# A change to a kernel

A Trainium2 kernel in raw Bass. Each change is traced through the code before it is run; then its result is given, and at the end why.

## The inputs

From the reference program:

~~~python
kernel_name = 'mk_adaln_ffn_d2_seqx_r8_7c649d'
~~~

The reference program's inputs, by name, type and shape:

~~~text
x: float32 [64, 32, 512]
cond_512: float32 [64, 64]
L0_cond_weights: float32 [4, 32, 32, 3]
L0_cond_biases: float32 [4, 32]
L0_cond_mod_w: float32 [4, 32, 64]
L0_cond_mod_b: float32 [4, 32]
L0_ffn_gate_w: float32 [16, 512]
L0_ffn_bias: float32 [16]
L0_ffn_Wg: float32 [16, 256, 512]
L0_ffn_Wu: float32 [16, 256, 512]
L0_ffn_Wd: float32 [16, 512, 256]
L0_ffn_Sg: float32 [256, 512]
L0_ffn_Su: float32 [256, 512]
L0_ffn_Sd: float32 [512, 256]
L1_cond_weights: float32 [4, 32, 32, 3]
L1_cond_biases: float32 [4, 32]
L1_cond_mod_w: float32 [4, 32, 64]
L1_cond_mod_b: float32 [4, 32]
L1_ffn_W_base: float32 [512, 512]
L1_ffn_b_base: float32 [512]
L1_ffn_W_gate: float32 [8, 512]
L1_ffn_A: float32 [8, 16, 512]
L1_ffn_B: float32 [8, 512, 16]
~~~

## The kernel

This version passes the check below. Parts that the changes do not touch are left out, as marked.

~~~python
import numpy as np
from contextlib import ExitStack
import concourse.bass as bass
import concourse.mybir as mybir
P = 128
B, C, L = 64, 32, 512
SPG = P // C
NG = B * C // P
STYLE, LAYERS, TAPS = 64, 4, 3
NTAP = 17
HC = L // P
E0, TOP0, I0 = 16, 4, 256
IC = I0 // P
E1, R1, TOP1 = 8, 16, 2
GU = 2 * I0
PACK = HC * (L + E1 + E1 * R1) + L
DOWN = HC * GU
NPACK = 1 + E0 + 1
TILES = NG * TOP0 + E0
CAP = NG * P
SPARE = E0 * CAP
ROWS = SPARE + E0 * P
PADDED = L + 2
CONV_SCALE = 1.0 / float(np.sqrt(C * TAPS ** 2))
EPS = 1e-8
BLUR = 0.125
C_ID, C_TRI, C_ONE = 0, P, 2 * P
C_E = 3 * P
C_T = C_E + E0
C_P = C_T + TILES
C_SP = C_P + 1
C_FIRST = C_SP + E0
C_END = C_FIRST + E0
def build(nc, a, out):
    F, R, I, U = mybir.dt.float32, mybir.dt.float32r, mybir.dt.int32, mybir.dt.uint32
    ALU, ACT, AX = mybir.AluOpType, mybir.ActivationFunctionType, mybir.AxisListType
    ADD, SUB, MUL = ALU.add, ALU.subtract, ALU.mult
    ds = bass.ds
    ctx = ExitStack()
    with ctx:
        top = [nc.sbuf_base]
        def at(name, shape, dt, offset=None):
            size = int(np.prod(shape[1:])) * 4
            if offset is None:
                offset = (top[0] + 31) // 32 * 32
                top[0] = offset + size
            return nc.alloc_sbuf_tensor_at(name, shape, dt, offset=offset), offset
        def new(name, shape, dt=F):
            return at(name, shape, dt)[0]
# ... lines 50 to 54 left out
        SLOT = 2 * PACK
# ... lines 56 to 80 left out
        dtmp = new("dtmp", [P, 2, LAYERS, NG])
# ... lines 82 to 84 left out
        gateF = new("gateF", [P, HC, E0])
        gateT = new("gateT", [P, 2, HC, E0], R)
        gbias = new("gbias", [P, E0])
        tg = new("tg", [P, 2, E0])
# ... lines 89 to 99 left out
        before = new("before", [P, E0])
# ... lines 101 to 116 left out
        nil = new("nil", [P, 1])
        warm = new("warm", [P, 2])
        o = in34_end
        craw, cf, cu, csq = [], [], [], []
# ... lines 121 to 136 left out
        bank = [ctx.enter_context(nc.psum_tensor(f"bank{k}", [P, 512], F)) for k in range(8)]
        xtok = nc.dram_tensor("token_x", (NG * P, L), F).ap()
        ytok = nc.dram_tensor("token_y", (NG * P, L), F).ap()
        xs = nc.dram_tensor("sorted_x", (ROWS, L), F).ap()
        ys = nc.dram_tensor("tile_y", (TILES * P, L), F).ap()
        x1d = nc.dram_tensor("x1_rows", (NG * P, L), F).ap()
        LAST = 4
        RANK = P
        HT = 2 * P
        def place(package):
            return (package + 2) % 3
        def hold(eng, semaphore, count):
            eng.wait_ge(semaphore, count)
            eng.nop(nofuse=True)
        def sem(name):
            return ctx.enter_context(nc.semaphore(name))
        s_setup_in = [sem(f"setup_in{k}") for k in range(3)]
        s_const = sem("const_in")
# ... lines 155 to 158 left out
        s_sq = sem("style_squares")
        s_dsum = sem("demod_sums")
        s_dvar = sem("demod_var")
        s_root = sem("demod_root")
        s_scales = sem("scales_ready")
        s_taps = [sem(f"taps_ready{c}") for c in range(2)]
        s_pads = sem("pads_zeroed")
# ... lines 166 to 191 left out
        s_zero = sem("zero_rows")
# ... lines 193 to 225 left out
        NB = NG // 2
        BANKS = 12
        CREDIT = 2
        def body_loop(eng, body, first=0):
            with eng.Fori(first, NB - 1) as i:
                body(i, False)
            body(NB - 1, True)
        def nothing(k):
            pass
        def staggered(eng, body, late):
            body(0, False, nothing)
            with eng.Fori(1, NB - 1) as i:
                body(i, False, late(i - 1))
            body(NB - 1, True, late(NB - 2))
        @block.sync
        def _(sp):
            sp.dma_start(con[:, :], a["consts"]).then_inc(s_const, 16)
            sp.dma_start(styl[:, :], a["style_t"]).then_inc(s_setup_in[0], 16)
            sp.dma_start(modT[:, :, :, :, :], a["mod_t"]).then_inc(s_setup_in[0], 16)
            sp.dma_start(vec[:, :, :, :], a["vecs"]).then_inc(s_setup_in[0], 16)
            sp.dma_start(craw[0][:, :, :], a["conv0"]).then_inc(s_setup_in[1], 16)
            sp.dma_start(craw[1][:, :, :], a["conv1"]).then_inc(s_setup_in[2], 16)
            sp.dma_start(gateF[:, :, :], a["gate_t"]).then_inc(s_const, 16)
            sp.dma_start(gbias[:, :], a["gate_bias"]).then_inc(s_const, 16)
            sp.dma_start(bb[:, :], a["base_bias"]).then_inc(s_const, 16)
            for g in range(2):
                sp.dma_start(xrow[:, g, :], a["x"][g]).then_inc(s_x[0][g], 16)
            for u in range(2):
                sp.sem_inc(s_saved[u], 16)
            def chain0(i, last):
                if not last:
                    for u in range(2):
                        sp.wait_ge(s_val[0], BANKS * i + 1 + u)
                        sp.dma_start(xrow[:, u, :], a["x"][ds(2 * i + 2 + u, 1), :, :].rearrange("a p l -> p (a l)"))\
                          .then_inc(s_x[0][u], 16)
                for u in range(2):
                    sp.wait_ge(s_crow[0], 2 * i + u + 1)
                    sp.dma_start(xtok[ds((2 * i + u) * P, P), :], crow[:, u, :]).then_inc(s_saved[u], 16)
            with sp.Fori(0, NB - 1) as i:
                chain0(i, False)
            def load(h, u, src, row, free=True):
                if free:
                    sp.wait_ge(s_txt, 2 * h + u - 1)
                sp.dma_start(tin[:, u, :], src[ds(row, P), :]).then_inc(s_tx[u], 16)
# ... lines 270 to 282 left out
            def block_of(t):
                return sp.value_load(tab[0:1, 1, ds(t, 1)], min_val=0, max_val=SPARE - P)
# ... lines 285 to 290 left out
            def load1(g, u):
                sp.dma_start(xrow[:, u, :], a["x"][ds(g, 1), :, :].rearrange("a p l -> p (a l)"))\
                  .then_inc(s_x[1][u], 16)
                sp.dma_start(gath[:, u, TOP0, :], ytok[ds(g * P, P), :]).then_inc(s_gsh[u], 16)
            def keep_x1(g, u):
                sp.wait_ge(s_comb, g + 1)
                sp.dma_start(x1d[ds(g * P, P), :], xrow[:, u, :]).then_inc(s_x1s[u], 16)
# ... lines 298 to 303 left out
            def residual(i):
                for u in range(2):
                    hold(sp, s_x1s[u], 16 * i + 16)
                    sp.wait_ge(s_fin, 2 * i + u + 1)
                    sp.dma_start(res[:, u, :], x1d[ds((2 * i + u) * P, P), :]).then_inc(s_res[u], 16)
            def store_out(i):
                for u in range(2):
                    sp.wait_ge(s_fin, 2 * i + u + 1 + CREDIT)
                    sp.dma_start(out[ds((2 * i + u) * P, P), :], yo[:, u, :]).then_inc(s_out[u], 16)
            def next_in(i):
                for u in range(2):
                    hold(sp, s_x1s[u], 16 * i + 16)
                    sp.wait_ge(s_val[1], BANKS * i + 1 + u)
                    load1(2 * i + 2 + u, u)
                for u in range(2):
                    keep_x1(2 * i + 2 + u, u)
# ... lines 320 to 327 left out
            for u in range(2):
                sp.wait_ge(s_out[u], 16 * (NB + 1))
        def chain_scalar(act, c):
            def body(i, last, late):
                k = 0
                for layer, u, h in ([(0, 0, 0), (0, 1, 0)] + [(1, u, h) for u in range(2) for h in range(2)]
                                    + [(2, u, h) for u in range(2) for h in range(2)]):
                    g = 2 * i + u
                    k += 1
                    b = bank[BANK_OF[layer][u][h]]
                    if (layer, u) == (2, 1):
                        act.wait_ge(s_pairs[c], 2 * i + 1)
                    else:
                        act.wait_ge(s_split[c], BANKS * i + k)
                    hold(act, s_conv[c], BANKS * i + k)
                    v = val[:, (k + 1) % 2, 1:L + 1]
                    s_, b_ = scl[:, c, layer, ds(g, 1)], bia[:, c, layer, ds(g, 1)]
                    if layer == 1:
                        one, rest = (0, slice(1, L)) if h == 0 else (L - 1, slice(0, L - 1))
                        act.activation(v[:, one:one + 1], b[:, one:one + 1], ACT.Identity, scale=s_,
                                       bias=edge[:, c, ds(g, 1)])
                        act.activation(v[:, rest], b[:, rest], ACT.Identity, scale=s_, bias=b_)\
                           .then_inc(s_val[c], 1)
                    else:
                        act.activation(v, b[:, :], ACT.Identity, scale=s_, bias=b_).then_inc(s_val[c], 1)
                    late(k)
                if not last:
                    for u in range(2):
                        k += 1
                        act.wait_ge(s_pairs[c], 2 * i + 2)
                        act.wait_ge(s_x[c][u], 16 * i + 32)
                        if c == 1:
                            act.wait_ge(s_comb, 2 * i + 3 + u)
                        act.activation(val[:, (k + 1) % 2, 1:L + 1], xrow[:, u, :], ACT.Copy,
                                       scale=mod_s[:, c, 0, ds(2 * i + 2 + u, 1)]).then_inc(s_val[c], 1)
                for u in range(2):
                    if c == 0:
                        act.wait_ge(s_saved[u], 16 * i + 16)
                    hold(act, s_conv[c], BANKS * i + 11 + u)
                    act.activation(crow[:, u, :], bank[BANK_OF[3][u][0]][:, :], ACT.Identity,
                                   scale=scl[:, c, 3, ds(2 * i + u, 1)], bias=vec[:, c, 1, 3:4])\
                       .then_inc(s_crow[c], 1)
            for u in range(2):
                act.wait_ge(s_x[c][u], 16)
                if c == 1:
                    act.wait_ge(s_comb, u + 1)
                act.activation(val[:, u, 1:L + 1], xrow[:, u, :], ACT.Copy, scale=mod_s[:, c, 0, u:u + 1])\
                   .then_inc(s_val[c], 1)
            return body
        def chain_xt_high(act, c, i):
            for u in range(2):
                act.wait_ge(s_xt[c], 2 * i + u + 1)
                act.activation(xT[:, u, 0, :, :].rearrange("p c t -> p (c t)"), bank[6 + u][:, :], ACT.Copy)\
                   .then_inc(s_xth[c], 1)
        BANK_OF = {0: [[0], [1]], 1: [[2, 3], [4, 5]], 2: [[0, 1], [2, 3]], 3: [[4], [5]]}
        def split_of(dve, c, n, src, dst):
            dve.tensor_copy(dst(0), src).then_inc(s_hi[c], 1)
            dve.wait_ge(s_hi[c], n)
            dve.tensor_tensor(dst(1), src, dst(0).bitcast(F), SUB).then_inc(s_split[c], 1)
        def split(dve, c, n, slot_, dst):
            dve.wait_ge(s_val[c], n)
            split_of(dve, c, n, val[:, slot_, 1:L + 1], dst)
        def pair_split(dve, c, i, u):
            n = BANKS * i + 9 + 2 * u
            even, odd = val[:, 0, :], val[:, 1, :]
            dve.wait_ge(s_val[c], n + 1)
            dve.wait_ge(s_split[c], n - 1)
            dve.tensor_tensor(pair_even[:, :], even[:, 1:L + 1], odd[:, 1:L + 1], ADD)
            dve.tensor_tensor(pair_odd[:, 0:L + 1], odd[:, 0:L + 1], even[:, 1:L + 2], ADD).then_inc(s_pairs[c], 1)
            dve.wait_ge(s_pairs[c], 2 * i + u + 1)
            split_of(dve, c, n, pair_even[:, :], lambda p: in4[:, u, 0, p, 1:L + 1])
            split_of(dve, c, n + 1, pair_odd[:, 0:L + 1], lambda p: in4[:, u, 1, p, 0:L + 1])
        def chain_xt_low(dve, c, i):
            for u in range(2):
                dve.wait_ge(s_xth[c], 2 * i + u + 1)
                dve.tensor_tensor(xT[:, u, 1, :, :].rearrange("p c t -> p (c t)"), bank[6 + u][:, :],
                                  xT[:, u, 0, :, :].rearrange("p c t -> p (c t)").bitcast(F), SUB)\
                   .then_inc(s_xtl[c], 1)
        def chain_vector(dve, c, ahead=None):
            def dst1(u):
                return lambda p: in1[:, u, p, 1:L + 1]
            def body(i, last, late, middle=None):
                k = 0
                for dst in ([(lambda p, u=u: in2[:, u, p, 1:L + 1]) for u in range(2)]
                            + [(lambda p, u=u, h=h: in3[:, u, h, p, 1:L + 1]) for u in range(2) for h in range(2)]):
                    k += 1
                    split(dve, c, BANKS * i + k + 2, (k + 1) % 2, dst)
                    late(k)
                for u in range(2):
                    k += 2
                    pair_split(dve, c, i, u)
                    late(k)
                if not last:
                    if middle:
                        middle(i)
                    for u in range(2):
                        k += 1
                        split(dve, c, BANKS * i + k + 2, (k + 1) % 2, dst1(u))
                late(BANKS)
            for u in range(2):
                if ahead:
                    ahead(u)
                split(dve, c, u + 1, u, dst1(u))
            return body
        PARTS = ((0, 0), (0, 1), (1, 0))
        def products(pe, dst, terms, start=True, stop=True):
            n = len(terms) * len(PARTS)
            k = 0
            for lhs, rhs in terms:
                for p, q in PARTS:
                    mm = pe.matmul(dst, lhs(p), rhs(q), start=start and k == 0, stop=stop and k == n - 1)
                    k += 1
            return mm
        def chain_tensor(pe, c):
            def tap(n):
                return lambda p: taps[c][:, p, n, :]
            def body(i, last, late):
                for u in range(2):
                    pe.wait_ge(s_split[c], BANKS * i + 1 + u)
                    products(pe, bank[BANK_OF[0][u][0]][:, :],
                             [(tap(k), lambda p, u=u, k=k: in1[:, u, p, k:k + L]) for k in range(TAPS)])\
                        .then_inc(s_conv[c], 1)
                    late(1 + u)
                for u in range(2):
                    pe.wait_ge(s_split[c], BANKS * i + 3 + u)
                    for h in range(2):
                        products(pe, bank[BANK_OF[1][u][h]][:, :],
                                 [(tap(3 + 4 - 2 * k + h), lambda p, u=u, k=k: in2[:, u, p, k:k + L])
                                  for k in range(TAPS)]).then_inc(s_conv[c], 1)
                    late(4 + 2 * u)
                for u in range(2):
                    pe.wait_ge(s_split[c], BANKS * i + 6 + 2 * u)
                    for h, where in ((0, ((1, 0), (0, 1), (1, 1))), (1, ((0, 1), (1, 1), (0, 2)))):
                        products(pe, bank[BANK_OF[2][u][h]][:, :],
                                 [(tap(9 + k), lambda p, u=u, s=s, q=q: in3[:, u, s, p, q:q + L])
                                  for k, (s, q) in enumerate(where)]).then_inc(s_conv[c], 1)
                    late(8 + 2 * u)
                for u in range(2):
                    pe.wait_ge(s_split[c], BANKS * i + 10 + 2 * u)
                    products(pe, bank[BANK_OF[3][u][0]][:, :],
                             [(tap(12 + k), lambda p, u=u, s=s, q=q: in4[:, u, s, p, q:q + L])
                              for k, (s, q) in enumerate(((0, 0), (1, 0), (0, 1), (1, 1), (0, 2)))]).then_inc(s_conv[c], 1)
                    late(11 + u)
            return body
        def chain_turn(pe, c, i):
            for u in range(2):
                if c == 0:
                    pe.wait_ge(s_slots, i + 1)
                else:
                    pe.wait_ge(s_fin, 2 * i + u + 1)
                pe.wait_ge(s_crow[c], 2 * i + u + 1)
                for j in range(HC):
                    mm = pe.transpose(bank[6 + u][:, j * P:(j + 1) * P], crow[:, u, j * P:(j + 1) * P], ident)
                mm.then_inc(s_xt[c], 1)
        def XT(u):
            return [(lambda p, j=j: xT[:, u, p, j, :]) for j in range(HC)]
        @block.scalar
        def _(act):
            for c in range(2):
                act.wait_ge(s_setup_in[1 + c], 16)
                for lay, src in ((0, 0), (1, 12), (2, 6), (3, 9)):
                    ins = act.activation(csq[c][:, 3 * lay:3 * lay + 3, :], craw[c][:, src:src + 3, :], ACT.Square,
                                         scale=CONV_SCALE)
                ins.then_inc(s_squared, 1)
            act.wait_ge(s_dvar, 1)
            act.activation(dtmp[:, :, :, :], dem[:, :, :, :], ACT.Sqrt).then_inc(s_root, 1)
            act.wait_ge(s_scales, 1)
            def gate_tanh(i, first=6):
                for u in range(2):
                    act.wait_ge(s_gate[0], 2 * i + u + 1)
                    act.activation(tg[:, u, :], bank[first + u][:, 0:E0], ACT.Tanh, scale=0.5)\
                       .then_inc(s_tanh, 1)
            def late0(i):
                def late(k):
                    if k == 2:
                        chain_xt_high(act, 0, i)
                    if k == 4:
                        gate_tanh(i)
                return late
            act.wait_ge(s_const, 64)
            act.activation(warm[:, 0:1], ident[:, 0:1], ACT.Tanh)
            staggered(act, chain_scalar(act, 0), late0)
            chain_xt_high(act, 0, NB - 1)
            gate_tanh(NB - 1, LAST)
            act.sem_inc(s_ty, CREDIT)
            def xt_high(h, u):
                act.wait_ge(s_txt, 2 * h + u + 1)
                act.activation(xT[:, u, 0, :, :].rearrange("p c t -> p (c t)"), bank[6 + u][:, :], ACT.Copy)\
                   .then_inc(s_txh, 1)
            def zt_high(h, u):
                act.wait_ge(s_tzt, 2 * h + u + 1)
                act.activation(zT[:, u, 0, :, :].rearrange("p c t -> p (c t)"), bank[2 + u][:, 0:I0], ACT.Copy)\
                   .then_inc(s_tzh, 1)
            def silu(h, u):
                act.wait_ge(s_tup, 2 * h + u + 1)
                act.activation(sg[:, u, :], bank[u][:, 0:I0], ACT.Silu).then_inc(s_tsg, 1)
            def rows(h, u):
                act.wait_ge(s_tdn, 2 * h + u + 1)
                act.wait_ge(s_tys[u], 16 * h + 16)
                act.activation(ty[:, u, :], bank[4 + u][:, :], ACT.Copy).then_inc(s_ty, 1)
            for u in range(2):
                act.sem_inc(s_tys[u], 16)
            def save(h, u, dst, k):
                hold(act, s_ty, 2 * h + u + 1 + CREDIT)
                act.dma_start(dst[ds(k * P, P), :], ty[:, u, :]).then_inc(s_tys[u], 16)
            def tiles(h0, n, dst):
# ... lines 534 to 559 left out
                def late(k):
                    if k == 2:
                        chain_xt_high(act, 1, i)
                    if k == 4:
                        for u in range(2):
                            act.wait_ge(s_lmax, 2 * i + u + 1)
                            act.activation(lg[:, u, 8:16], bank[6 + u][:, 0:E1], ACT.Exp, bias=lg[:, u, 1:2],
                                           accum_out=lg[:, u, 2:3]).then_inc(s_exp, 1)
                    if k == 8:
                        for u in range(2):
                            act.wait_ge(s_ht, 2 * i + u + 1)
                            act.activation(hwT[:, u, 0, :], bank[6 + u][:, HT:HT + P], ACT.Copy).then_inc(s_hth, 1)
                return late
            act.activation(warm[:, 1:2], ident[:, 0:1], ACT.Exp)
            staggered(act, chain_scalar(act, 1), late1)
            rest = late1(NB - 1)
            for k in range(BANKS + 1):
                rest(k)
        @block.tensor
        def _(pe):
            pe.wait_ge(s_setup_in[0], 48)
            sview = styl[:, :].rearrange("k (g b) -> k b g", b=SPG)
            for c in range(2):
                for layer in range(LAYERS):
                    for b in range(SPG):
                        mm = pe.matmul(bank[0][:, (c * LAYERS + layer) * NG:(c * LAYERS + layer + 1) * NG],
                                       modT[:, c, layer, b, :], sview[:, b, :], start=b == 0, stop=b == SPG - 1)
            mm.then_inc(s_sty, 1)
            pe.wait_ge(s_sq, 1)
            for c in range(2):
                for layer in range(LAYERS):
                    n = (c * LAYERS + layer) * NG
                    mm = pe.matmul(bank[1][:, n:n + NG], csq[c][:, 3 * layer, :], dtmp[:, c, layer, :],
                                   start=True, stop=True)
            mm.then_inc(s_dsum, 1)
            pe.wait_ge(s_taps[0], 1)
            pe.wait_ge(s_pads, 1)
            pe.wait_ge(s_const, 64)
            def gate(i, first=6):
                for u in range(2):
                    pe.wait_ge(s_xtl[0], 2 * i + u + 1)
                    products(pe, bank[first + u][:, 0:E0],
                             [(x, lambda p, j=j: gateT[:, p, j, :]) for j, x in enumerate(XT(u))])\
                        .then_inc(s_gate[0], 1)
            def ranks(i, b=6):
                pe.wait_ge(s_hot, i + 1)
                for u in range(2):
                    dst = bank[b][:, RANK + u * E0:RANK + (u + 1) * E0]
                    pe.matmul(dst, con[:, C_TRI:C_TRI + P], picked[:, u, :], start=True, stop=False)
                    if u == 1:
                        pe.matmul(dst, con[:, C_ONE:C_ONE + P], picked[:, 0, :], start=False, stop=False)
                    mm = pe.matmul(dst, con[:, C_ONE:C_ONE + P], before[:, :], start=False, stop=True)
                mm.then_inc(s_rank, 1)
            def late0(i):
                def late(k):
                    if k == 2:
                        chain_turn(pe, 0, i)
                    if k == 4:
                        gate(i)
                    if k == 10:
                        ranks(i)
                return late
            staggered(pe, chain_tensor(pe, 0), late0)
            chain_turn(pe, 0, NB - 1)
            gate(NB - 1, LAST)
            def last_ranks():
                pe.wait_ge(s_ty, CREDIT + 2)
                ranks(NB - 1, LAST + 1)
            def total():
                pe.wait_ge(s_slots, NB + 1)
                pe.wait_ge(s_ty, CREDIT + 4)
                pe.matmul(bank[LAST + 1][:, 0:E0], con[:, C_ONE:C_ONE + P], before[:, :], start=True, stop=True)\
                  .then_inc(s_cnt, 1)
            def turn(h, u):
                pe.wait_ge(s_tx[u], 16 * h + 16)
                for j in range(HC):
                    mm = pe.transpose(bank[6 + u][:, j * P:(j + 1) * P], tin[:, u, j * P:(j + 1) * P], ident)
                mm.then_inc(s_txt, 1)
            def up(h, u, package, half):
                ready, where = package
                if half == 0:
                    hold(pe, s_pk, ready)
                    pe.wait_ge(s_txl, 2 * h + u + 1)
                js = range(HC // 2) if half == 0 else range(HC // 2, HC)
                mm = products(pe, bank[u][:, :],
                              [(XT(u)[j], lambda p, j=j: where(p, j * GU)) for j in js],
                              start=half == 0, stop=half == 1)
                if half == 1:
                    mm.then_inc(s_tup, 1)
            def turn_z(h, u):
                pe.wait_ge(s_tz, 2 * h + u + 1)
                for j in range(IC):
                    mm = pe.transpose(bank[2 + u][:, j * P:(j + 1) * P], z[:, u, j * P:(j + 1) * P], ident)
                mm.then_inc(s_tzt, 1)
            def down(h, u, package):
                where = package[1]
                pe.wait_ge(s_tzl, 2 * h + u + 1)
                pe.wait_ge(s_ty, 2 * h + u + 1)
                products(pe, bank[4 + u][:, :],
                         [(lambda p, j=j: zT[:, u, p, j, :], lambda p, j=j: where(p, DOWN + j * L))
                          for j in range(IC)]).then_inc(s_tdn, 1)
            def tiles(h0, n, package, between=()):
# ... lines 662 to 697 left out
            def chosen(k):
                number = pe.value_load(tab[0:1, 0, ds(k, 1)], min_val=1, max_val=E0)
                off = place(number) * SLOT
                return number * 2 + 2, lambda p, n: flat[:, ds(off + (p * PACK + n), 512)]
            tiles(NG // 2, TILES // 2, chosen)
            pe.wait_ge(s_taps[1], 1)
            pe.wait_ge(s_pads, 2)
            pe.wait_ge(s_pk, 2 * NPACK)
            W1 = place(NPACK - 1)
            NA = E1 + E1 * R1
# ... lines 708 to 727 left out
            def base_products(u, first):
                products(pe, bank[first + u][:, :],
                         [(x, lambda p, j=j: pack[:, W1, p, j * L:(j + 1) * L]) for j, x in enumerate(XT(u))],
                         stop=False)
            def low_products(i, u, first):
                pe.wait_ge(s_htl, 2 * i + u + 1)
                products(pe, bank[first + u][:, :],
                         [(lambda p: hwT[:, u, p, :], lambda p: pack[:, W1, p, HC * (L + NA):HC * (L + NA) + L])],
                         start=False).then_inc(s_sum, 1)
            staggered(pe, chain_tensor(pe, 1), late1)
            rest = late1(NB - 1)
            for k in range(5):
# ... lines 740 to 745 left out
        def build_taps(eng, c, link):
            w, f, u_ = craw[c], cf[c], cu[c]
            eng.tensor_scalar(f[:, 0:3, :], w[:, 0:3, :], CONV_SCALE, None, MUL)
            eng.tensor_scalar(f[:, 9:12, :], w[:, 6:9, :], CONV_SCALE, None, MUL)
            gain = 2 * BLUR * CONV_SCALE
            eng.tensor_scalar(u_[:, 0, :, :], w[:, 3:6, :], gain, None, MUL)
            eng.tensor_scalar(u_[:, 2, :, :], w[:, 9:12, :], BLUR * CONV_SCALE, None, MUL)
            link(eng.tensor_scalar(u_[:, 1, :, :], w[:, 3:6, :], 3 * gain, None, MUL))
            one, three = u_[:, 0, :, :], u_[:, 1, :, :]
            t = [f[:, 3 + r, :] for r in range(6)]
# ... lines 756 to 772 left out
            link(eng.tensor_copy(taps[c][:, 0, :, :], f[:, :, :]))
            eng.tensor_tensor(taps[c][:, 1, :, :], f[:, :, :], taps[c][:, 0, :, :].bitcast(F), SUB)\
               .then_inc(s_taps[c], 1)
        @block.vector
        def _(dve):
            count = [0]
            def link(ins):
                count[0] += 1
                ins.then_inc(s_chain, 1)
                dve.wait_ge(s_chain, count[0])
            tt, ts = dve.tensor_tensor, dve.tensor_scalar
            def clear_pads():
                for n in (0, L + 1):
                    dve.memset(val[:, :, n:n + 1], 0.0)
                for t_ in (in1, in2):
                    v = t_[:, :, :, :].rearrange("p u h n -> p (u h) n")
                    for n in (0, L + 1):
                        dve.memset(v[:, :, n:n + 1].bitcast(F), 0.0)
                for t_ in (in3, in4):
                    v = t_[:, :, :, :, :].rearrange("p u s h n -> p (u s h) n")
                    for n in (0, L + 1):
                        link(dve.memset(v[:, :, n:n + 1].bitcast(F), 0.0))
            dve.wait_ge(s_setup_in[1], 16)
            build_taps(dve, 0, link)
            dve.wait_ge(s_taps[0], 1)
            dve.wait_ge(s_squared, 2)
            for c in range(2):
                qv = csq[c][:, :, :].rearrange("p (l k) n -> p l k n", k=3)
                link(tt(qv[:, :, 0, :], qv[:, :, 0, :], qv[:, :, 1, :], ADD))
                link(tt(qv[:, :, 0, :], qv[:, :, 0, :], qv[:, :, 2, :], ADD))
            dve.wait_ge(s_sty, 1)
            dve.wait_ge(s_setup_in[0], 48)
            for c in range(2):
                for lay in range(LAYERS):
                    n = (c * LAYERS + lay) * NG
                    ins = ts(mod_s[:, c, lay, :], bank[0][:, n:n + NG], vec[:, c, 0, lay:lay + 1], None, ADD)
            link(ins)
            tt(dtmp[:, :, :, :], mod_s[:, :, :, :], mod_s[:, :, :, :], MUL).then_inc(s_sq, 1)
            dsum = dem[:, :, :, :].rearrange("p c l g -> p (c l g)")
            dve.wait_ge(s_dsum, 1)
            ts(dsum, bank[1][:, 0:2 * LAYERS * NG], EPS, None, ADD).then_inc(s_dvar, 1)
            dve.wait_ge(s_dvar, 1)
            dve.wait_ge(s_root, 1)
            root = dtmp[:, :, :, :].rearrange("p c l g -> p (c l g)")
            r2 = scl[:, :, :, :].rearrange("p c l g -> p (c l g)")
            link(dve.reciprocal(root, root))
            link(tt(r2, root, root, MUL))
            link(tt(r2, r2, dsum, MUL))
            link(ts(r2, r2, -0.5, 1.5, MUL, ADD))
            link(tt(dsum, r2, root, MUL))
            for c in range(2):
                into = [mod_s[:, c, 0, :], dem[:, c, 1, :], mod_s[:, c, 2, :], mod_s[:, c, 3, :]]
                outof = [dem[:, c, 0, :], mod_s[:, c, 1, :], dem[:, c, 2, :], dem[:, c, 3, :]]
                for lay in range(LAYERS - 1):
                    tt(scl[:, c, lay, :], outof[lay], into[lay + 1], MUL)
                    link(ts(bia[:, c, lay, :], into[lay + 1], vec[:, c, 1, lay:lay + 1],
                            2.0 if lay == 1 else 1.0, MUL, MUL))
                dve.tensor_copy(scl[:, c, 3, :], outof[3])
                link(ts(edge[:, c, :], bia[:, c, 1, :], 1.75 / 2.0, None, MUL))
            dve.wait_ge(s_const, 64)
            link(dve.tensor_copy(gateT[:, 0, :, :], gateF[:, :, :]))
            link(tt(gateT[:, 1, :, :], gateF[:, :, :], gateT[:, 0, :, :].bitcast(F), SUB))
            clear_pads()
            dve.memset(before[:, :], 0.0)
            dve.memset(nil[:, :], 0.0).then_inc(s_zero, 1)
            dve.wait_ge(s_zero, 1)
            dve.tensor_copy(tg[:, 0, 0:1], nil[:, :]).then_inc(s_scales, 1)
            dve.wait_ge(s_scales, 1)
            dve.tensor_copy(tg[:, 0, 0:1], nil[:, :]).then_inc(s_pads, 1)
            dve.sem_inc(s_slots, 1)
            STEPS = 10
            def late0(i):
                n = 0
                def step(ins):
                    nonlocal n
                    n += 1
                    ins.then_inc(s_score, 1)
                    hold(dve, s_score, STEPS * i + n)
                shape = [P, 2, TOP0, E0]
                def choose():
                    dve.wait_ge(s_tanh, 2 * i + 2)
                    step(ts(sc[:, :, :], tg[:, :, :], 0.5, 0.5, MUL, ADD))
                    step(tt(sc[:, :, :], sc[:, :, :], gbias[:, :].rearrange("p (a e) -> p a e", a=1)
                            .broadcast_to([P, 2, E0]), ADD))
                    dve.max(m8[:, 0, :], sc[:, 0, :])
                    step(dve.max(m8[:, 1, :], sc[:, 1, :]))
                    dve.max_index(i8[:, 0, :], m8[:, 0, :], sc[:, 0, :])
                    step(dve.max_index(i8[:, 1, :], m8[:, 1, :], sc[:, 1, :]))
                    dve.tensor_copy(topv[:, ds(2 * i, 2), :], m8[:, :, :])
                    step(dve.tensor_copy(itop[:, :, :], i8[:, :, :]))
                    dve.tensor_copy(topi[:, ds(2 * i, 2), :], itop[:, :, 0:TOP0])
                    step(tt(hot[:, :, :, :], con[:, C_E:C_E + E0].rearrange("p (a b e) -> p a b e", a=1, b=1)
                            .broadcast_to(shape),
                            itop[:, :, 0:TOP0].rearrange("p u (k a) -> p u k a", a=1).broadcast_to(shape),
                            ALU.is_equal))
                    dve.tensor_reduce(picked[:, :, :], hot[:, :, :, :].rearrange("p u k e -> p u e k"), AX.X, ADD)\
                       .then_inc(s_hot, 1)
                def place_rows(b=6):
                    dve.wait_ge(s_rank, i + 1)
                    tt(rank[:, :, :], bank[b][:, RANK:RANK + 2 * E0].rearrange("p (u e) -> p u e", u=2),
                       con[:, C_FIRST:C_FIRST + E0].rearrange("p (a e) -> p a e", a=1)
                       .broadcast_to([P, 2, E0]), ADD)
                    step(tt(before[:, :], before[:, :], picked[:, 0, :], ADD))
                    step(tt(hot[:, :, :, :], hot[:, :, :, :],
                            rank[:, :, :].rearrange("p u (a e) -> p u a e", a=1).broadcast_to(shape), MUL))
                    step(tt(before[:, :], before[:, :], picked[:, 1, :], ADD))
                    step(dve.tensor_reduce(slotf[:, :, :], hot[:, :, :, :], AX.X, ADD))
                    dve.tensor_copy(slot[:, ds(2 * i, 2), :], slotf[:, :, :]).then_inc(s_slots, 1)
                def late(k):
                    if k == 2:
                        chain_xt_low(dve, 0, i)
                    if k == 4:
                        choose()
                    if k == 10:
                        place_rows()
                return late, choose, place_rows
            staggered(dve, chain_vector(dve, 0), lambda i: late0(i)[0])
            chain_xt_low(dve, 0, NB - 1)
            last_choose, last_place = late0(NB - 1)[1:]
            v = [plan[:, k, :] for k in range(10)]
            n_tiles, starts, t0, t1, inside = v[0], v[1], v[2], v[3], v[4]
            def plan_padding():
                dve.wait_ge(s_cnt, 1)
                link(dve.tensor_copy(counts[:, :], bank[LAST + 1][:, 0:E0]))
                link(ts(t0, counts[:, :], float(P - 1), None, ADD))
                link(dve.tensor_copy(plani[:, 0, :], t0))
                link(ts(plani[:, 1, :], plani[:, 0, :], 7, None, ALU.logical_shift_right))
                link(dve.tensor_copy(n_tiles, plani[:, 1, :]))
                link(ts(n_tiles, n_tiles, 1.0, None, ALU.max))
                link(ts(t0, counts[:, :], con[:, C_P:C_P + 1], None, ADD))
                link(ts(t1, n_tiles, float(P), None, MUL))
                link(tt(inside, t0, t1, ALU.is_lt))
                link(tt(t0, t0, con[:, C_FIRST:C_FIRST + E0], ADD))
                link(tt(t0, t0, con[:, C_SP:C_SP + E0], SUB))
                link(tt(t0, t0, inside, MUL))
                link(tt(t0, t0, con[:, C_SP:C_SP + E0], ADD))
                dve.tensor_copy(padi[:, :], t0).then_inc(s_padi, 1)
                dve.wait_ge(s_padi, 1)
            def plan_starts():
                src, dst, d = 0, 5, 1
                while d < E0:
                    dve.tensor_copy(plan[:, dst, 0:d], plan[:, src, 0:d])
                    link(tt(plan[:, dst, d:E0], plan[:, src, d:E0], plan[:, src, 0:E0 - d], ADD))
                    src, dst, d = dst, dst + 1, 2 * d
                assert src == 8
                link(tt(starts, v[8], n_tiles, SUB))
                dve.memset(plan[:, 9, 0:1], 0.0)
                link(tt(plan[:, 9, 1:E0], starts[:, 0:E0 - 1], starts[:, 1:E0], SUB))
                link(ts(plan[:, 9, 1:E0], plan[:, 9, 1:E0], float(P), float(CAP), MUL, ADD))
            t_iota = con[0:1, C_T:C_T + TILES]
            by_tile = [1, TILES, E0]
            def plan_packages():
                link(tt(cmp_t[:, :, :], t_iota.rearrange("p (t a) -> p t a", a=1).broadcast_to(by_tile),
                        starts[0:1, :].rearrange("p (a e) -> p a e", a=1).broadcast_to(by_tile), ALU.is_ge))
                link(dve.tensor_reduce(tabf[:, 0, :], cmp_t[:, :, :], AX.X, ADD))
            def plan_rows():
                link(tt(cmp_t[:, :, :], cmp_t[:, :, :],
                        plan[0:1, 9, :].rearrange("p (a e) -> p a e", a=1).broadcast_to(by_tile), MUL))
                link(dve.tensor_reduce(tabf[:, 2, :], cmp_t[:, :, :], AX.X, ADD))
            def plan_table():
                link(ts(t0[:, 0:1], v[8][:, E0 - 1:E0], -1.0, None, ADD))
                link(ts(tabf[:, 1, :], t_iota, t0[0:1, 0:1], float(P), ALU.min, MUL))
                link(tt(tabf[:, 1, :], tabf[:, 1, :], tabf[:, 2, :], ADD))
                link(ts(tabf[:, 2, 0:E0], starts[0:1, :], float(NG), None, ADD))
                dve.tensor_copy(tab[:, :, :], tabf[:, :, :]).then_inc(s_route, 1)
                dve.wait_ge(s_route, 1)
            chosen_all = [P, NG, TOP0, E0]
            def plan_results():
                link(ts(t0, starts, float(P), None, MUL))
                link(tt(t0, t0, con[:, C_FIRST:C_FIRST + E0], SUB))
                link(tt(hot_all[:, :, :, :], con[:, C_E:C_E + E0].rearrange("p (a b e) -> p a b e", a=1, b=1)
                        .broadcast_to(chosen_all),
                        topi[:, :, :].rearrange("p g (k a) -> p g k a", a=1).broadcast_to(chosen_all),
                        ALU.is_equal))
            def plan_results_rows():
                link(tt(hot_all[:, :, :, :], hot_all[:, :, :, :],
                        t0.rearrange("p (a b e) -> p a b e", a=1, b=1).broadcast_to(chosen_all), MUL))
                dve.tensor_copy(slots_f[:, :, :], slot[:, :, :])
                link(dve.tensor_reduce(moved[:, :, :], hot_all[:, :, :, :], AX.X, ADD))
                link(tt(moved[:, :, :], moved[:, :, :], slots_f[:, :, :], ADD))
                dve.tensor_copy(yslot[:, :, :], moved[:, :, :]).then_inc(s_yslot, 1)
            def xt_low(h, u):
                dve.wait_ge(s_txh, 2 * h + u + 1)
                tt(xT[:, u, 1, :, :].rearrange("p c t -> p (c t)"), bank[6 + u][:, :],
                   xT[:, u, 0, :, :].rearrange("p c t -> p (c t)").bitcast(F), SUB).then_inc(s_txl, 1)
            def zt_low(h, u):
                dve.wait_ge(s_tzh, 2 * h + u + 1)
                tt(zT[:, u, 1, :, :].rearrange("p c t -> p (c t)"), bank[2 + u][:, 0:I0],
                   zT[:, u, 0, :, :].rearrange("p c t -> p (c t)").bitcast(F), SUB).then_inc(s_tzl, 1)
            def gated(h, u):
                dve.wait_ge(s_tsg, 2 * h + u + 1)
                tt(z[:, u, :], bank[u][:, I0:GU], sg[:, u, :], MUL).then_inc(s_tz, 1)
            def tiles(h0, n, first=None, between=()):
                def pair(h):
                    xt_low(h + 1, 0)
                    zt_low(h, 0)
                    gated(h, 1)
                    xt_low(h + 1, 1)
                    zt_low(h, 1)
                    gated(h + 1, 0)
# ... lines 973 to 992 left out
            clear_pads()
            dve.tensor_copy(tg[:, 0, 0:1], nil[:, :]).then_inc(s_pads, 1)
            dve.sem_inc(s_fin, CREDIT)
            link(dve.tensor_reduce(wsum[:, :], topv[:, :, 0:TOP0], AX.X, ADD))
# ... lines 997 to 1001 left out
            LOW_STEPS = 10
# ... lines 1003 to 1016 left out
            def body1(i, last, late):
                k = 0
                def step(ins):
                    nonlocal k
                    k += 1
                    ins.then_inc(s_chain, 1)
                    hold(dve, s_chain, start1 + (TOP0 - 1) * i + k)
                def middle(i_):
                    combine(i_ + 1, step)
                chain1(i, last, late, middle)
            def late1(i):
                n = 0
                def step(ins):
                    nonlocal n
                    n += 1
                    ins.then_inc(s_low, 1)
                    hold(dve, s_low, LOW_STEPS * i + n)
                def largest(u):
                    dve.wait_ge(s_gate[1], 2 * i + u + 1)
                    step(dve.tensor_reduce(lg[:, u, 0:1], bank[6 + u][:, 0:E1], AX.X, ALU.max))
                    ts(lg[:, u, 1:2], lg[:, u, 0:1], -1.0, None, MUL).then_inc(s_lmax, 1)
                def weigh():
                    both = lambda a_, b_: lg[:, :, a_:b_]
                    one = lambda u, a_, b_: lg[:, u, a_:b_]
                    e_iota = con[:, C_E:C_E + E1]
                    def each(make):
                        make(0)
                        step(make(1))
# ... lines 1045 to 1062 left out
                def rank_low(u):
                    dve.wait_ge(s_hth, 2 * i + u + 1)
                    tt(hwT[:, u, 1, :], bank[6 + u][:, HT:HT + P], hwT[:, u, 0, :].bitcast(F), SUB)\
                        .then_inc(s_htl, 1)
                def result(u):
                    first = 0 if isinstance(i, int) and i == NB - 1 else 6
                    dve.wait_ge(s_sum, 2 * i + u + 1)
                    dve.wait_ge(s_out[u], 16 * i + 16)
                    dve.wait_ge(s_bias, 2 * i + u + 1)
                    tt(yo[:, u, :], bank[first + u][:, :], res[:, u, :], ADD).then_inc(s_fin, 1)
                def late(k):
                    if k == 2:
                        chain_xt_low(dve, 1, i)
                    for at_, part in ((4, largest), (6, rank_low), (BANKS, result)):
                        if k == at_:
                            for u in range(2):
                                part(u)
                    if k == 4:
                        weigh()
# ... lines 1082 to 1087 left out
        def _(pool):
            count = [0]
            def link(ins):
                count[0] += 1
                ins.then_inc(s_pchain, 1)
                pool.wait_ge(s_pchain, count[0])
# ... lines 1094 to 1098 left out
            def whole(number):
                return a["packs"][ds(number, 1), :, :].rearrange("a p n -> p (a n)")
            HALVES = (slice(0, PACK // 2), slice(PACK // 2, PACK))
            def load_pack(h, b):
                pool.dma_start(raws[b], whole(3 * h + b)).then_inc(s_raw[b], 16)
            def high_pack(h, b):
                for k, cols in enumerate(HALVES):
                    pool.dma_start(pack[:, place(b), 0, cols], whole(3 * h + b)[:, cols]).then_inc(s_pk_hi[b][k], 16)
            def split_pack(h, b):
                hold(pool, s_raw[b], 16 * h + 16)
                for k, cols in enumerate(HALVES):
                    hold(pool, s_pk_hi[b][k], 16 * h + 16)
                    pool.tensor_tensor(pack[:, place(b), 1, cols], raws[b][:, cols],
                                       pack[:, place(b), 0, cols].bitcast(F), SUB).then_inc(s_pk, 1)
                pool.wait_ge(s_pk, 2 * (3 * h + b + 1))
            pool.wait_ge(s_val[0], 1)
# ... lines 1115 to 1119 left out
            def scatters(i, first=False):
# ... lines 1121 to 1126 left out
                for u in range(2):
# ... lines 1128 to 1133 left out
                    for k in range(TOP0):
                        pool.indirect_dma_start(out=xs,
                                                out_offset=bass.IndirectOffsetOnAxis(ap=idx[:, u, k:k + 1], axis=0),
                                                in_=prow[:, u, :], in_offset=None).then_inc(s_scat[u], 16)
            scatters(0, first=True)
            with pool.Fori(1, NB - 1) as i:
# ... lines 1140 to 1147 left out
            for e in range(E0):
                pool.indirect_dma_start(out=xs, out_offset=bass.IndirectOffsetOnAxis(ap=padi[:, e:e + 1], axis=0),
                                        in_=zero[:, :], in_offset=None).then_inc(s_padded, 16)
            pool.wait_ge(s_route, 1)
            split_pack(0, 1)
            load_pack(1, 1)
            split_pack(0, 2)
            def package(h, b, more=True):
                through = pool.value_load(tab[0:1, 2, ds(3 * h + b - 3, 1)], min_val=NG, max_val=NG + TILES)
                hold(pool, s_tdn, through)
                high_pack(h, b)
                if more:
                    load_pack(h + (b + 2) // 3, (b + 2) % 3)
                split_pack(h, b)
# ... lines 1162 to 1166 left out
            def add_shared(h, u):
                hold(pool, s_x[1][u], 16 * h + 16)
                hold(pool, s_gsh[u], 16 * h + 16)
                pool.tensor_tensor(xrow[:, u, :], xrow[:, u, :], gath[:, u, TOP0, :], ADD).then_inc(s_xsum, 1)
            def add_bias(h, u):
                hold(pool, s_res[u], 16 * h + 16)
                pool.tensor_tensor(res[:, u, :], res[:, u, :], bb[:, :], ADD).then_inc(s_bias, 1)
# ... lines 1174 to 1178 left out
            def gather(g, u):
                pool.tensor_copy(idx[:, u, :], yslot[:, ds(g, 1), :].rearrange("p a k -> p (a k)"))\
                    .then_inc(s_idx, 1)
                hold(pool, s_idx, NG + g + 1)
                for k in range(TOP0):
                    pool.indirect_dma_start(out=gath[:, u, k, :], out_offset=None, in_=ys,
                                            in_offset=bass.IndirectOffsetOnAxis(ap=idx[:, u, k:k + 1], axis=0))\
                        .then_inc(s_gat[u], 16)
            for u in range(2):
                gather(u, u)
            def body1(i, residual=True):
                for u in range(2):
                    pool.wait_ge(s_comb, 2 * i + u + 1)
                    gather(2 * i + 2 + u, u)
                for u in range(2):
                    add_shared(i + 1, u)
                if residual:
                    for u in range(2):
                        add_bias(i - 1, u)
# ... lines 1198 to 1228 left out
        for n, (layer, turned) in enumerate(((0, 1), (1, 0), (2, 1), (3, 1), (1, 1))):
# ... lines 1230 to 1235 left out
    def rows(m, chunks):
        return m.reshape(chunks, P, -1).transpose(1, 0, 2)
# ... lines 1238 to 1241 left out
    def expert(m, wg, wu, wd):
        gu = np.concatenate([rows(wg.T, HC), rows(wu.T, HC)], axis=2)
        packs[m, :, 0:DOWN] = gu.reshape(P, -1)
        packs[m, :, DOWN:DOWN + IC * L] = rows(wd.T, IC).reshape(P, -1)
# ... lines 1246 to 1254 left out
def kernel(x, cond_512, **weights):
    import concourse.bacc as bacc
    from concourse.bass_utils import run_bass_kernel_spmd
    w = {k: np.asarray(v) for k, v in weights.items()}
    arrays = laid_out(np.asarray(x), np.asarray(cond_512), w)
    nc = bacc.Bacc("TRN2", target_bir_lowering=False, num_devices=1)
    a = {k: nc.dram_tensor(f"in_{k}", v.shape, mybir.dt.float32, kind="ExternalInput").ap()
         for k, v in arrays.items()}
    out = nc.dram_tensor("out", (NG * P, L), mybir.dt.float32, kind="ExternalOutput").ap()
    build(nc, a, out)
    r = run_bass_kernel_spmd(nc, [{f"in_{k}": v for k, v in arrays.items()}], core_ids=[0])
    return r.results[0]["out"].reshape(B, C, L)
~~~

## The check

Each version is built for the chip and then run in the instruction-level simulator with its race detector on. The run must end, and the outputs must be finite and agree with the reference within bounds. A version can fail by a data race, a semaphore race, a deadlock, NaN or inf, wrong values, a read of memory that it has not written, or a refusal by the build. The simulator fills memory that was never written with NaN and refuses most reads of bytes that still belong to an earlier tile.

## Change 1, to the kernel above

~~~diff
--- before.py
+++ after.py
@@ -489,6 +489,8 @@
                     ins = act.activation(csq[c][:, 3 * lay:3 * lay + 3, :], craw[c][:, src:src + 3, :], ACT.Square,
                                          scale=CONV_SCALE)
                 ins.then_inc(s_squared, 1)
+            act.wait_ge(s_sq, 1)
+            chain0 = chain_scalar(act, 0)
             act.wait_ge(s_dvar, 1)
             act.activation(dtmp[:, :, :, :], dem[:, :, :, :], ACT.Sqrt).then_inc(s_root, 1)
             act.wait_ge(s_scales, 1)
@@ -506,7 +508,7 @@
                 return late
             act.wait_ge(s_const, 64)
             act.activation(warm[:, 0:1], ident[:, 0:1], ACT.Tanh)
-            staggered(act, chain_scalar(act, 0), late0)
+            staggered(act, chain0, late0)
             chain_xt_high(act, 0, NB - 1)
             gate_tanh(NB - 1, LAST)
             act.sem_inc(s_ty, CREDIT)
@@ -808,6 +810,15 @@
                     ins = ts(mod_s[:, c, lay, :], bank[0][:, n:n + NG], vec[:, c, 0, lay:lay + 1], None, ADD)
             link(ins)
             tt(dtmp[:, :, :, :], mod_s[:, :, :, :], mod_s[:, :, :, :], MUL).then_inc(s_sq, 1)
+            dve.wait_ge(s_const, 64)
+            dve.tensor_copy(gateT[:, 0, :, :], gateF[:, :, :])
+            clear_pads()
+            tt(gateT[:, 1, :, :], gateF[:, :, :], gateT[:, 0, :, :].bitcast(F), SUB)
+            dve.memset(before[:, :], 0.0)
+            dve.memset(nil[:, :], 0.0).then_inc(s_zero, 1)
+            dve.wait_ge(s_zero, 1)
+            dve.tensor_copy(tg[:, 0, 0:1], nil[:, :]).then_inc(s_pads, 1)
+            chain0 = chain_vector(dve, 0)
             dsum = dem[:, :, :, :].rearrange("p c l g -> p (c l g)")
             dve.wait_ge(s_dsum, 1)
             ts(dsum, bank[1][:, 0:2 * LAYERS * NG], EPS, None, ADD).then_inc(s_dvar, 1)
@@ -829,16 +840,7 @@
                             2.0 if lay == 1 else 1.0, MUL, MUL))
                 dve.tensor_copy(scl[:, c, 3, :], outof[3])
                 link(ts(edge[:, c, :], bia[:, c, 1, :], 1.75 / 2.0, None, MUL))
-            dve.wait_ge(s_const, 64)
-            link(dve.tensor_copy(gateT[:, 0, :, :], gateF[:, :, :]))
-            link(tt(gateT[:, 1, :, :], gateF[:, :, :], gateT[:, 0, :, :].bitcast(F), SUB))
-            clear_pads()
-            dve.memset(before[:, :], 0.0)
-            dve.memset(nil[:, :], 0.0).then_inc(s_zero, 1)
-            dve.wait_ge(s_zero, 1)
-            dve.tensor_copy(tg[:, 0, 0:1], nil[:, :]).then_inc(s_scales, 1)
-            dve.wait_ge(s_scales, 1)
-            dve.tensor_copy(tg[:, 0, 0:1], nil[:, :]).then_inc(s_pads, 1)
+                dve.tensor_copy(tg[:, c, 0:1], nil[:, :]).then_inc(s_scales, 1)
             dve.sem_inc(s_slots, 1)
             STEPS = 10
             def late0(i):
@@ -886,7 +888,7 @@
                     if k == 10:
                         place_rows()
                 return late, choose, place_rows
-            staggered(dve, chain_vector(dve, 0), lambda i: late0(i)[0])
+            staggered(dve, chain0, lambda i: late0(i)[0])
             chain_xt_low(dve, 0, NB - 1)
             last_choose, last_place = late0(NB - 1)[1:]
             v = [plan[:, k, :] for k in range(10)]
~~~

### Trace

1. Hunks in diff order.
- ACT: `chain0 = chain_scalar(act, 0)` moves ahead of `s_dvar`, behind a new `act.wait_ge(s_sq, 1)`. The prologue reads `xrow` and `mod_s[:, 0, 0, u]`, writes `val` and increments `s_val[0]`.
- ACT: `staggered` takes the body already made.
- DVE: the `gateT` writes, `clear_pads()`, the `before`/`nil` memsets and the `s_pads` increment move to just after `s_sq`. `chain0 = chain_vector(dve, 0)` follows them, ahead of the read of `bank[1]`. Its prologue reads `val`, writes `in1` and increments `s_hi[0]` and `s_split[0]`.
- DVE: the old block goes. `s_scales` is now incremented once per `c` through `tg[:, c, 0:1]`, and the old waits on `s_zero` and `s_scales` leave that place.
- DVE: `staggered` takes `chain0`.

2. ACT prologue: is `mod_s` written before it is read as a scale? DVE runs eight `ts(mod_s[...], bank[0]...)`, then `link(ins)` waits for the last, then `tt(dtmp, mod_s, mod_s, MUL).then_inc(s_sq, 1)`. The Trainium skill makes the VectorE queue strict FIFO and requires a semaphore for a read after a write; `link` is that semaphore. ACT waits on `s_sq` at 1, behind that linked chain. `xrow` is covered by `act.wait_ge(s_x[c][u], 16)`. Later setup lines only read `mod_s`. Closed.

3. Can the new order of waits deadlock? ACT needs `s_sq`, which DVE gives after `s_squared` at 2 (ACT, earlier) and `s_sty` (PE). DVE's prologue needs `s_val[0]` at 1 and 2, which ACT gives before its wait on `s_dvar`. PE needs `s_sq` for the second matmul set and gives `s_dsum`; DVE then gives `s_dvar`, ACT `s_root`. No cycle appears.

4. `gateT`: the copy into part 0 has lost its `link`. Part 1 reads part 0 after `clear_pads()`, whose `link(dve.memset(...))` calls wait for later instructions of the same queue. `gateF` is loaded under `s_const`, four transfers of 16, which makes the awaited 64. Part 1 comes before the `nil` memset and its `s_zero` wait, then `s_pads`; PE waits on `s_pads` before `gate`. Closed.

5. `val` pads: DVE writes columns 0 and L+1, while ACT may write columns 1 to L at the same moment. The columns are disjoint. The `in1` pads are written before `split_of` writes columns 1 to L, and PE waits on `s_pads`. These accesses are clean.

6. `s_scales`: ACT waits for 1, now reached after the `c == 0` round. That round ends in `link(ts(edge[:, c, :], ...))`, which covers `scl`, `bia` and `edge` for chain 0. The `c == 1` round comes before all later DVE work, and ACT's chain 1 runs after many waits on that work. `nil` is written under `s_zero`. The `tg` write for `c == 1` precedes the DVE `xT` work that PE's gate needs, so ACT's tanh output follows it. Closed.

7. What did the old position of `s_pads` and of the first `s_split[0]` guarantee? DVE formerly incremented both after `ts(dsum, bank[1][:, 0:2 * LAYERS * NG], EPS, None, ADD)`. Now the DVE order is: `s_sq`, pads, `s_pads` to 1, prologue u=0 (`s_split[0]` to 1), prologue u=1 (`s_split[0]` to 2), `dve.wait_ge(s_dsum, 1)`, read of `bank[1]`.

8. PE by hand. With NG = 16 and LAYERS = 4, the demodulation sums fill `bank[1][:, 0:128]`, and the last matmul gives `s_dsum`. PE then waits for `s_taps[0]` at 1, `s_pads` at 1 and `s_const` at 64. All three can be met before DVE reaches its `bank[1]` read. `staggered` runs `body(0, False, nothing)`. For u=0, `pe.wait_ge(s_split[c], 1)`, then nine matmuls into `bank[0]`, whose setup contents DVE had read before `s_sq`. For u=1, `pe.wait_ge(s_split[c], 2)`, then `products(pe, bank[BANK_OF[0][u][0]][:, :], ...)`; `BANK_OF[0]` is `[[0], [1]]`, so this writes all 512 columns of `bank[1]`.

9. Is there any other wait on PE that follows the DVE read of `bank[1]`? `late(1 + u)` is `nothing` in the first trip. `s_dvar` is awaited by ACT and DVE, and `s_scales` by ACT; in the printed PE path neither is awaited. In the old code `s_pads` carried this order; now its increment comes before the read. `s_split[0]` at 2 is also before it.

10. So PE's write of `bank[1]` and DVE's read of columns 0 to 127 are unordered. In time, DVE's read may well come while PE is busy with the nine matmuls into `bank[0]`, but no semaphore states that. The Trainium skill's PSUM page says that TensorE writing and VectorE reading the same bank and quadrant must be guarded by a semaphore, since the chip does not arbitrate. The finding is a write after read with no edge, on one bank and identical columns.

11. Middle and last trips: for i of 1 and up, PE's layer-0 work follows `s_split[0]` values of 13 and more, which come from DVE instructions after the whole setup. Only the first trip is exposed.

12. Remaining place: `pool.wait_ge(s_val[0], 1)` formerly implied the end of demodulation, through ACT's wait on `s_scales`. Now by itself it implies only `s_sq`, not that PE has finished reading `csq`. Whether the following loads reuse those bytes (`o = in34_end`) lies in left-out lines, so this stays a second, unproved suspicion of the same kind.

13. Weighing: deadlock, legality of operands and uninitialised reads close. The missing order on `bank[1]` holds on every schedule as an absent edge, even where timing would give the right values. The forecast is that the race detector reports a data race between PE's first layer-0 product for u=1 and DVE's read of the demodulation sums, if the overlaid setup buffers are not reported earlier.

Verdict before the run: it fails with a data race (chance of passing: 6 in 100).

### Result

The version failed with a data race.

~~~text
PsumBankConflict: PSUM bank conflict (core 0): DVE READ(bank1) and the earlier PE WRITE(bank1) both use PSUM bank 1, partitions 0-31, and nothing orders them: the earlier instruction is PE instruction #58 and engine DVE is only synchronized with PE instructions through #40.
Prior Instruction I-1418 :  PE Matmult out=[dt.float32@bank1_set:[[512, 128], [1, 512]]] in=[dt.float32r@in1_51_set+1030:[[2056, 128], [1, 512]], dt.float32r@taps0_49_set+2432:[[4352, 128], [1, 128]]] start_tensor_calc=False stop_tensor_calc=True tile_size=(128, 128) tile_position=(0, 0)  update:S[conv_bank0]++1
Current Instruction I-3505 : DVE TensorScalarPtr wait:S[demod_sums]>=1 out=[dt.float32@dem_73_set:[[128, 128], [1, 128]]] in=[dt.float32@bank1_set:[[512, 128], [1, 128]], 0.00000001] op0=AluOpType.add reverse0=False op1=AluOpType.bypass reverse1=False apply_transpose=False is_tensor_scalar_addr=False is_scalar_tensor_tensor=False is_tensor_tensor_scan=False negate_second_output=False  update:S[demod_var]++1
Prior Instruction Traceback:
  File
~~~

## Trying a fix

Steps 8 to 10 found this fault. DVE TensorScalarPtr I-3505 reads bank1 after demod_sums; PE #58, I-1418, writes it, and DVE knows PE only through #40. PE needs a wait on s_dvar. As a precaution against step 12's likely csq reuse, Pool gets a wait on s_scales, restoring its former order.

~~~diff
--- before.py
+++ after.py
@@ -598,4 +598,5 @@
             pe.wait_ge(s_pads, 1)
             pe.wait_ge(s_const, 64)
+            pe.wait_ge(s_dvar, 1)
             def gate(i, first=6):
                 for u in range(2):
@@ -1115,4 +1116,5 @@
                 pool.wait_ge(s_pk, 2 * (3 * h + b + 1))
             pool.wait_ge(s_val[0], 1)
+            pool.wait_ge(s_scales, 1)
             for b in (0, 2):
                 load_pack(0, b)
~~~

The s_dvar increment sits on the DVE read of bank[1], so PE's u=1 product now follows it. From PE, DVE needs nothing later than s_dsum, which PE gives before the new wait, and ACT gives s_val[0] before its own wait on s_dvar, so no cycle arises. Pool again starts after the demodulation, as before the change, and the second s_scales increment follows the counted one. The remaining risk is another setup overlay in left-out lines that relied on the old position of the first s_val[0] or s_pads. Chance of passing: 85 in 100.

The patched version passed the check.

The run confirms the patched version in the simulator; it was not run on a chip. The PE wait cures the fault, but also holds back the u=0 products into `bank[0]`, which need not wait. The Pool wait rests on left-out lines, and no run tested it alone. "restoring its former order" is false: `s_scales` at 1 formerly followed both `c` rounds and now follows only the `c == 0` round.

## Why change 1 failed

The deciding rule is the Trainium skill's, from its PSUM page: accesses by two engines to one PSUM bank and quadrant need a semaphore.

Before the change, the `s_pads` increment and both `s_split[0]` increments of the prologue followed DVE's read on its queue.

A chip is exposed as well: the skill reports that collisions raise an error and return wrong read data. The overlap on hardware was not run.

The trace in hindsight. The forecast was right. Steps 7 to 9 decided it: they set the early increments against the read of `bank[1]` and found no later wait on PE.

One phrase in step 10 is false: "on one bank and identical columns". PE writes all 512 columns and DVE reads columns 0 to 127, so the read covers a quarter of the written columns.

Step 12 rested on left-out lines. The patched version adds a Pool wait at that place, so its passing run neither confirms nor refutes the suspicion. The same run agrees with steps 4 to 6: it reported no race on `gateT`, the pads, `tg` or the scales. It also ended without a deadlock, as step 3 argued, with the two added waits in place.

To carry over. When setup work or a chain's prologue is moved ahead of a PSUM read, list which increments used to follow that read, and check that the next access by another engine to that bank and quadrant is still ordered after the read, directly or through other waits.
